# Work-weighted placement of the maximum pass beside the attention steps, spread-out background loads in the attention phase, and a reordered residual load in the router phase

A Trainium2 kernel in raw Bass, reviewed for correctness before it was run.

## The reference

~~~python
import numpy as np
import jax
import jax.numpy as jnp
def _softmax(x, axis=-1):
    return jax.nn.softmax(x, axis=axis)
def _gelu(x):
    return jax.nn.gelu(x, approximate=True)
def _silu(x):
    return jax.nn.silu(x)
def _sigmoid(x):
    return jax.nn.sigmoid(x)
def _layernorm(x, axis=-1, eps=1e-05):
    m = jnp.mean(x, axis=axis, keepdims=True)
    v = jnp.var(x, axis=axis, keepdims=True)
    return (x - m) / jnp.sqrt(v + eps)
def _scatter_add(tgt, idx, src, axis=0):
    return tgt.at[idx].add(src)
def _segment_sum(src, seg, n):
    return jax.ops.segment_sum(src, seg, n)
kernel_name = 'mk_seq_preln_d1_jaxref_r4_4ca510'
def setup_inputs(seed: int=0):
    np.random.seed(seed)
    _w = jnp.asarray
    def _L0_attn_setup():
        import jax, jax.numpy as jnp
        import numpy as np
        NUM_HEADS = 16
        HIDDEN = 256
        HEAD_DIM = HIDDEN // NUM_HEADS
        GROUP_SIZE = 64
        def _attention(q, k, v, head_dim):
            scores = jnp.einsum('bghqd,bghkd->bghqk', q, k) / head_dim ** 0.5
            w = jax.nn.softmax(scores, axis=-1)
            return jnp.einsum('bghqk,bghkd->bghqd', w, v)
        key = jax.random.key(seed)
        k1, k2, k3 = jax.random.split(key, 3)
        hidden_states = jax.random.normal(k1, (2, 2048, HIDDEN), dtype=jnp.float32)
        w_qkv = jax.random.normal(k2, (3 * HIDDEN, HIDDEN), dtype=jnp.float32) * 0.02
        b_qkv = jax.random.normal(k3, (3 * HIDDEN,), dtype=jnp.float32) * 0.02
        return {'hidden_states': hidden_states, 'w_qkv': w_qkv, 'b_qkv': b_qkv}
    _L0_attn_in = _L0_attn_setup()
    def _L0_ffn_setup():
        import jax, jax.numpy as jnp
        import numpy as np
        EPS = 1e-05
        def _layernorm(x, w, b):
            mu = jnp.mean(x, axis=-1, keepdims=True)
            var = jnp.mean((x - mu) ** 2, axis=-1, keepdims=True)
            return (x - mu) * jax.lax.rsqrt(var + EPS) * w + b
        def _rope_tables(T, D, base=10000.0):
            inv_freq = 1.0 / base ** (jnp.arange(0, D, 2, dtype=jnp.float32) / D)
            t = jnp.arange(T, dtype=jnp.float32)
            freqs = jnp.einsum('i,j->ij', t, inv_freq)
            emb = jnp.concatenate([freqs, freqs], axis=-1)
            return (jnp.cos(emb), jnp.sin(emb))
        def _rotate_half(x):
            x1, x2 = (x[..., :x.shape[-1] // 2], x[..., x.shape[-1] // 2:])
            return jnp.concatenate([-x2, x1], axis=-1)
        def _attn(x, ln_w, ln_b, conv_w, attn_w, proj_w, n_head):
            B, T, C = x.shape
            D = C // n_head
            h = _layernorm(x, ln_w, ln_b)
            hc = jnp.transpose(h, (0, 2, 1))
            hc = jnp.pad(hc, ((0, 0), (0, 0), (2, 0)))
            hc = jax.lax.conv_general_dilated(hc, conv_w, window_strides=(1,), padding='VALID', dimension_numbers=('NCH', 'OIH', 'NCH'), feature_group_count=C)
            h = jnp.transpose(hc, (0, 2, 1))
            qkv = h @ attn_w
            q, k, v = jnp.split(qkv, 3, axis=-1)
            q = q.reshape(B, T, n_head, D)
            k = k.reshape(B, T, n_head, D)
            v = v.reshape(B, T, n_head, D)
            cos, sin = _rope_tables(T, D)
            cos = cos[None, :, None, :]
            sin = sin[None, :, None, :]
            q = q * cos + _rotate_half(q) * sin
            k = k * cos + _rotate_half(k) * sin
            scores = jnp.einsum('bqhd,bkhd->bhqk', q, k) / jnp.sqrt(jnp.float32(D))
            causal = jnp.tril(jnp.ones((T, T), dtype=bool))
            scores = jnp.where(causal, scores, jnp.float32(-1e+30))
            p = jax.nn.softmax(scores, axis=-1)
            y = jnp.einsum('bhqk,bkhd->bqhd', p, v).reshape(B, T, C)
            return y @ proj_w
        def _moe(x, ln_w, ln_b, router_w, expert_wv, expert_proj):
            h = _layernorm(x, ln_w, ln_b)
            logits = h @ router_w
            expert_idx = jnp.argmax(logits, axis=-1)
            E = router_w.shape[-1]
            out = jnp.zeros_like(x)
            for e in range(E):
                gv = h @ expert_wv[e]
                gate_raw, value = jnp.split(gv, 2, axis=-1)
                y = gate_raw * jax.nn.sigmoid(gate_raw) * value @ expert_proj[e]
                out = out + jnp.where((expert_idx == e)[..., None], y, 0.0)
            return out
        C, H, E, B, T = (256, 16, 4, 4, 256)
        Dff = 4 * C
        key = jax.random.key(seed)
        ks = jax.random.split(key, 8)
        s = 0.02
        return {'x': jax.random.normal(ks[0], (B, T, C), dtype=jnp.float32), 'ln1_w': jnp.ones((C,), jnp.float32), 'ln1_b': jnp.zeros((C,), jnp.float32), 'ln2_w': jnp.ones((C,), jnp.float32), 'ln2_b': jnp.zeros((C,), jnp.float32), 'conv_w': jax.random.normal(ks[1], (C, 1, 3), dtype=jnp.float32) * 0.1, 'attn_w': jax.random.normal(ks[2], (C, 3 * C), dtype=jnp.float32) * s, 'proj_w': jax.random.normal(ks[3], (C, C), dtype=jnp.float32) * s, 'router_w': jax.random.normal(ks[4], (C, E), dtype=jnp.float32) * s, 'expert_wv': jax.random.normal(ks[5], (E, C, 2 * Dff), dtype=jnp.float32) * s, 'expert_proj': jax.random.normal(ks[6], (E, Dff, C), dtype=jnp.float32) * s}
    _L0_ffn_in = _L0_ffn_setup()
    _d = {'L0_attn_hidden_states': _L0_attn_in['hidden_states'], 'L0_attn_w_qkv': _L0_attn_in['w_qkv'], 'L0_attn_b_qkv': _L0_attn_in['b_qkv'], 'L0_ffn_ln1_w': _L0_ffn_in['ln1_w'], 'L0_ffn_ln1_b': _L0_ffn_in['ln1_b'], 'L0_ffn_ln2_w': _L0_ffn_in['ln2_w'], 'L0_ffn_ln2_b': _L0_ffn_in['ln2_b'], 'L0_ffn_conv_w': _L0_ffn_in['conv_w'], 'L0_ffn_attn_w': _L0_ffn_in['attn_w'], 'L0_ffn_proj_w': _L0_ffn_in['proj_w'], 'L0_ffn_router_w': _L0_ffn_in['router_w'], 'L0_ffn_expert_wv': _L0_ffn_in['expert_wv'], 'L0_ffn_expert_proj': _L0_ffn_in['expert_proj']}
    _x0 = _d['L0_attn_hidden_states']
    _d['L0_attn_hidden_states'] = jax.random.normal(jax.random.fold_in(jax.random.key(seed), 1), (2, 2048, 256), dtype=_x0.dtype)
    del _x0
    return _d
def reference(L0_attn_hidden_states, L0_attn_w_qkv, L0_attn_b_qkv, L0_ffn_ln1_w, L0_ffn_ln1_b, L0_ffn_ln2_w, L0_ffn_ln2_b, L0_ffn_conv_w, L0_ffn_attn_w, L0_ffn_proj_w, L0_ffn_router_w, L0_ffn_expert_wv, L0_ffn_expert_proj):
    def _L0_attn_ref(hidden_states, w_qkv, b_qkv):
        import jax, jax.numpy as jnp
        import numpy as np
        NUM_HEADS = 16
        HIDDEN = 256
        HEAD_DIM = HIDDEN // NUM_HEADS
        GROUP_SIZE = 64
        def _attention(q, k, v, head_dim):
            scores = jnp.einsum('bghqd,bghkd->bghqk', q, k) / head_dim ** 0.5
            w = jax.nn.softmax(scores, axis=-1)
            return jnp.einsum('bghqk,bghkd->bghqd', w, v)
        b, n, _ = hidden_states.shape
        h, d, G = (NUM_HEADS, HEAD_DIM, GROUP_SIZE)
        ng = n // G
        half = G // 2
        qkv = hidden_states @ w_qkv.T + b_qkv
        qkv = qkv.reshape(b, n, 3, h, d).transpose(2, 0, 3, 1, 4)
        q, k, v = (qkv[0], qkv[1], qkv[2])
        def grp(x):
            return x.reshape(b, h, ng, G, d).transpose(0, 2, 1, 3, 4)
        q, k, v = (grp(q), grp(k), grp(v))
        q1, q2 = (q[:, :, :, :half], q[:, :, :, half:])
        k1, k2 = (k[:, :, :, :half], k[:, :, :, half:])
        v1, v2 = (v[:, :, :, :half], v[:, :, :, half:])
        q2 = jnp.roll(q2, -half, axis=2)
        k2 = jnp.roll(k2, -half, axis=2)
        v2 = jnp.roll(v2, -half, axis=2)
        out1 = _attention(q1, k1, v1, d)
        out2 = _attention(q2, k2, v2, d)
        out = jnp.concatenate([out1, out2], axis=3)
        out = jnp.concatenate([out[:, :, :, :half], jnp.roll(out[:, :, :, half:], half, axis=2)], axis=3)
        out = out.transpose(0, 2, 1, 3, 4).reshape(b, n, h * d)
        return out
    def _L0_ffn_ref(x, ln1_w, ln1_b, ln2_w, ln2_b, conv_w, attn_w, proj_w, router_w, expert_wv, expert_proj):
        import jax, jax.numpy as jnp
        import numpy as np
        EPS = 1e-05
        def _layernorm(x, w, b):
            mu = jnp.mean(x, axis=-1, keepdims=True)
            var = jnp.mean((x - mu) ** 2, axis=-1, keepdims=True)
            return (x - mu) * jax.lax.rsqrt(var + EPS) * w + b
        def _rope_tables(T, D, base=10000.0):
            inv_freq = 1.0 / base ** (jnp.arange(0, D, 2, dtype=jnp.float32) / D)
            t = jnp.arange(T, dtype=jnp.float32)
            freqs = jnp.einsum('i,j->ij', t, inv_freq)
            emb = jnp.concatenate([freqs, freqs], axis=-1)
            return (jnp.cos(emb), jnp.sin(emb))
        def _rotate_half(x):
            x1, x2 = (x[..., :x.shape[-1] // 2], x[..., x.shape[-1] // 2:])
            return jnp.concatenate([-x2, x1], axis=-1)
        def _attn(x, ln_w, ln_b, conv_w, attn_w, proj_w, n_head):
            B, T, C = x.shape
            D = C // n_head
            h = _layernorm(x, ln_w, ln_b)
            hc = jnp.transpose(h, (0, 2, 1))
            hc = jnp.pad(hc, ((0, 0), (0, 0), (2, 0)))
            hc = jax.lax.conv_general_dilated(hc, conv_w, window_strides=(1,), padding='VALID', dimension_numbers=('NCH', 'OIH', 'NCH'), feature_group_count=C)
            h = jnp.transpose(hc, (0, 2, 1))
            qkv = h @ attn_w
            q, k, v = jnp.split(qkv, 3, axis=-1)
            q = q.reshape(B, T, n_head, D)
            k = k.reshape(B, T, n_head, D)
            v = v.reshape(B, T, n_head, D)
            cos, sin = _rope_tables(T, D)
            cos = cos[None, :, None, :]
            sin = sin[None, :, None, :]
            q = q * cos + _rotate_half(q) * sin
            k = k * cos + _rotate_half(k) * sin
            scores = jnp.einsum('bqhd,bkhd->bhqk', q, k) / jnp.sqrt(jnp.float32(D))
            causal = jnp.tril(jnp.ones((T, T), dtype=bool))
            scores = jnp.where(causal, scores, jnp.float32(-1e+30))
            p = jax.nn.softmax(scores, axis=-1)
            y = jnp.einsum('bhqk,bkhd->bqhd', p, v).reshape(B, T, C)
            return y @ proj_w
        def _moe(x, ln_w, ln_b, router_w, expert_wv, expert_proj):
            h = _layernorm(x, ln_w, ln_b)
            logits = h @ router_w
            expert_idx = jnp.argmax(logits, axis=-1)
            E = router_w.shape[-1]
            out = jnp.zeros_like(x)
            for e in range(E):
                gv = h @ expert_wv[e]
                gate_raw, value = jnp.split(gv, 2, axis=-1)
                y = gate_raw * jax.nn.sigmoid(gate_raw) * value @ expert_proj[e]
                out = out + jnp.where((expert_idx == e)[..., None], y, 0.0)
            return out
        n_head = 16
        x = x + _attn(x, ln1_w, ln1_b, conv_w, attn_w, proj_w, n_head)
        x = x + _moe(x, ln2_w, ln2_b, router_w, expert_wv, expert_proj)
        return x
    x = L0_attn_hidden_states
    x = x + _L0_attn_ref(_layernorm(x, axis=-1), L0_attn_w_qkv, L0_attn_b_qkv)
    x = x + _L0_ffn_ref(_layernorm(x, axis=-1), L0_ffn_ln1_w, L0_ffn_ln1_b, L0_ffn_ln2_w, L0_ffn_ln2_b, L0_ffn_conv_w, L0_ffn_attn_w, L0_ffn_proj_w, L0_ffn_router_w, L0_ffn_expert_wv, L0_ffn_expert_proj)
    return x
_drawn_inputs = setup_inputs
def setup_inputs(seed=0):
    import zlib
    import numpy as np
    out = dict(_drawn_inputs(seed))
    spreads = {'L0_ffn_ln1_w': (1.0, 0.6),
     'L0_ffn_ln1_b': (0.0, 0.8),
     'L0_ffn_ln2_w': (1.0, 0.6),
     'L0_ffn_ln2_b': (0.0, 0.8)}
    factors = {'L0_ffn_conv_w': 8.0,
     'L0_ffn_attn_w': 8.0,
     'L0_ffn_proj_w': 8.0,
     'L0_ffn_router_w': 3.443,
     'L0_ffn_expert_wv': 2.947,
     'L0_ffn_expert_proj': 2.955}
    for name, (base, spread) in spreads.items():
        noise = np.random.default_rng([zlib.crc32(name.encode()), seed]).standard_normal(out[name].shape)
        drawn = base * np.exp(spread * noise) if base else spread * noise
        out[name] = jnp.asarray(drawn.astype(out[name].dtype))
    for name, factor in factors.items():
        out[name] = (out[name] * factor).astype(out[name].dtype)
    return out
~~~

## The kernel before

This version passed the check below.

Parts that the change does not touch are left out, as marked.

~~~python
import concourse.bass as bass
from concourse import mybir
from contextlib import ExitStack
FP32 = mybir.dt.float32
BF16 = mybir.dt.bfloat16
ALU = mybir.AluOpType
ACT = mybir.ActivationFunctionType
AX = mybir.AxisListType
B = 2
T = 2048
C = 256
P = 128
NT = T // P
CH = C // P
H = 16
D = C // H
HG = 4
NG = H // HG
QC = 512
NC = T // QC
TC = QC // P
NTERM = 6
VW = D + 1
NP = 12
HD = 32
ONES2 = 1.0019378662109375
E4 = 4
F = 4 * C
NE = B * NT + E4 - 1
EPS = 1e-5
LEAD_A = 27
LEAD_B = 21
TERMS = [[0, 0, 1, 1, 0, 2], [0, 1, 0, 1, 2, 0]]
NMAX = 4
HALF_ROWS = NMAX * D
FIRST_ROW = [0, HALF_ROWS]
REST_ROW = [HALF_ROWS, 0]
M_ROW = [HALF_ROWS + (NTERM - NMAX) * D, (NTERM - NMAX) * D]
ROWS = [M_ROW[0] + 1, P]
N = B * NT
XW = 2 * C + 1
class Phase:
    def __init__(self, nc, ctx, tag):
        self.nc, self.ctx, self.tag = nc, ctx, tag
    def sb(self, name, shape, dt):
        return self.ctx.enter_context(self.nc.sbuf_tensor(name + self.tag, shape, dt))
    def sem(self, name):
        return self.ctx.enter_context(self.nc.semaphore(name + self.tag))
def project_phase(nc, PS, V, causal, src, add, w_dram, bias, ln_w, ln_b, conv_w, rope_c, rope_s, identf, identb,
                  pt, x_out, h_out):
    ctx = ExitStack()
    with ctx:
        ph = Phase(nc, ctx, "PB" if causal else "PA")
        sb, sem = ph.sb, ph.sem
        W = sb("W", [P, CH, 3 * C], FP32)
        X = sb("X", [P, N, C], FP32)
# ... lines 57 to 61 left out
        PB = sb("PB", [P, 2, 12, QC], BF16)
        IDF = sb("IDF", [P, P], FP32)
        IDB = sb("IDB", [P, P], BF16)
# ... lines 65 to 69 left out
        if causal:
            AD = sb("AD", [P, N, C], FP32)
# ... lines 72 to 74 left out
            RC = sb("RC", [P, NT, 2, D], FP32)
            RS = sb("RS", [P, NT, 2, D], FP32)
            LW = sb("LW", [P, CH], FP32)
            LB = sb("LB", [P, CH], FP32)
            CW = sb("CW", [P, CH, 3], FP32)
        else:
            BI = sb("BI", [P, 3 * C], FP32)
            BQ = sb("BQ", [P, C], FP32)
# ... lines 83 to 111 left out
        AHEAD = 2
        LQ = 6 if causal else 2
        LP = LQ + 3
        NSTAT = 2 if causal else 1
        STAT = NC + 2
        N_CONST = 16 * (8 if causal else 4)
        block = ctx.enter_context(nc.Block())
        @block.sync
        def _(sp):
            for b in range(B):
                for c in range(NC):
                    t = slice(TC * c, TC * (c + 1))
                    sp.dma_start(X[:, NT * b + TC * c:NT * b + TC * (c + 1), :], src(b)[:, t, :])\
                      .then_inc(rows[NC if b else c], 16)
                    if causal:
                        sp.dma_start(AD[:, NT * b + TC * c:NT * b + TC * (c + 1), :], add(b)[:, t, :])\
                          .then_inc(rows[NC if b else c], 16)
            if causal:
                for b in range(B):
# ... lines 131 to 145 left out
        def _(pool):
# ... lines 147 to 149 left out
            if causal:
                for k in range(B * NC):
                    t = slice(TC * k, TC * (k + 1))
                    if k < NC:
                        pool.wait_ge(rows[k], 32)
                    elif k == NC:
                        pool.wait_ge(rows[NC], 32 * NC)
                    pool.tensor_tensor(X[:, t, :], X[:, t, :], AD[:, t, :], ALU.add).then_inc(sum_ready, 1)
            def total(n):
# ... lines 159 to 238 left out
        def _(dve):
# ... lines 240 to 244 left out
            def statistics(b, j):
                k, j = divmod(j, STAT)
                t = slice(NT * b, NT * (b + 1))
                if j < NC:
                    if k == 0:
                        if causal:
                            dve.wait_ge(sum_ready, NC * b + j + 1)
                        elif b == 0:
                            dve.wait_ge(rows[j], 16)
                        else:
                            dve.wait_ge(rows[NC], 16 * NC)
                    for i in range(NT * b + TC * j, NT * b + TC * (j + 1)):
                        last = dve.bn_stats(st[:, i, :], (AD if k else X)[:, i, :])
# ... lines 258 to 263 left out
                else:
                    dve.wait_ge(sd_ready, NSTAT * b + k + 1)
                    link(dve.reciprocal(rs[:, t], sd[:, t]))
                    if causal and k == 0:
                        for n in range(NT * b, NT * (b + 1)):
                            last = dve.tensor_scalar(AD[:, n, :], X[:, n, :], mv[:, n, 0:1], rs[:, n:n + 1],
# ... lines 270 to 277 left out
            def convolve(k):
                b, q = divmod(k, NC)
                dve.wait_ge(ht_ready, TC * (k + 1))
                if k >= 2:
                    dve.wait_ge(qkv_done, TC * (k - 1))
                for tap in range(3):
                    for c in range(CH):
                        dst = hc[:, k % 2, c, :]
                        past = hT[:, c, b, q * QC + tap:(q + 1) * QC + tap]
                        if tap == 0:
                            last = dve.tensor_scalar(dst, past, CW[:, c, 0:1], None, ALU.mult)
                        else:
                            last = dve.scalar_tensor_tensor(out=dst, in0=past, scalar=CW[:, c, tap:tap + 1], in1=dst,
                                                            op0=ALU.mult, op1=ALU.add)
                    if tap < 2:
                        link(last)
                last.then_inc(hc_ready, 1)
            def rotate(n):
# ... lines 296 to 298 left out
                if causal:
# ... lines 300 to 305 left out
                    for lo in (0, half):
                        hi = half - lo
                        dve.tensor_tensor(rb4[:, :, :, lo:lo + half], s4[:, :, :, hi:hi + half],
                                          RS[:, i, :, lo:lo + half].unsqueeze(2).broadcast_to([P, 2, H, half]), ALU.mult)
                    dve.tensor_tensor(ra4, s4, RC[:, i, :, :].unsqueeze(2).broadcast_to([P, 2, H, D]), ALU.mult)\
                       .then_inc(ro_ready, 1)
                else:
# ... lines 313 to 319 left out
            def parts_out(n):
                k, i = divmod(n, TC)
                dve.wait_ge(pt_done, n + 1)
                if k >= 2:
# ... lines 324 to 331 left out
            for s in range(-AHEAD, N + LP):
                if 0 <= s < NSTAT * STAT:
                    statistics(1, s)
                if s + AHEAD < N:
                    normalise(s + AHEAD)
                if causal and s % TC == 0 and 0 < s <= N:
                    convolve(s // TC - 1)
                if 0 <= s - LQ < N:
# ... lines 340 to 343 left out
        def _(pe):
# ... lines 345 to 351 left out
            def project(n):
                k, i = divmod(n, TC)
                if causal:
                    pe.wait_ge(hc_ready, k + 1)
# ... lines 356 to 361 left out
                def rows_of(c):
                    if causal:
                        return hc[:, k % 2, c, i * P:(i + 1) * P]
                    return hT[:, c, n // NT, 2 + (n % NT) * P:2 + (n % NT + 1) * P]
                for c in range(CH):
                    pe.matmul(pQ[n % 2], rows_of(c), W[:, c, 0:2 * C], start=(c == 0), stop=(c == CH - 1))
# ... lines 368 to 370 left out
            def transpose_parts(n):
# ... lines 372 to 375 left out
                for k in range(12):
                    a, f = divmod(k, 4)
                    last = pe.transpose(pP[k // 6][:, k % 6, :], parts[:, n % 4, a, f * P:(f + 1) * P], IDB[:, :])
                last.then_inc(pt_done, 1)
            pe.wait_ge(consts, N_CONST)
            pe.wait_ge(zeroed, 2)
            for s in range(N + LP):
                if s < N:
                    transpose_rows(s)
                if 0 <= s - LQ < N:
                    project(s - LQ)
                if 0 <= s - LP < N:
                    transpose_parts(s - LP)
def attend_phase(nc, PS, V, causal, pt, mask_q, mask_k, identf, identb, m_dram, y_out, early=(), cleared=None):
    ctx = ExitStack()
    with ctx:
        ph = Phase(nc, ctx, "TB" if causal else "TA")
        sb, sem = ph.sb, ph.sem
        GG = B * NG
        E = HG if causal else 1
        if causal:
            STEPS = [(c, kt, max(0, kt - TC * c) * P) for c in range(NC) for kt in range(TC * (c + 1))]
        else:
            STEPS = [(c, TC * c + i, i * P) for c in range(NC) for i in range(TC)]
        NS = len(STEPS)
        START = [min(s for s in range(NS) if STEPS[s][0] == c) for c in range(NC)]
        LAST = [max(s for s in range(NS) if STEPS[s][0] == c) for c in range(NC)]
        PVLAG = 2
        LEAD = LEAD_B if causal else LEAD_A
        NPAR = 2 if causal else 3
        MC = 1 if causal else NC
        MT = TC * MC
        SC = 1 if causal else NC
        NY = 4 if causal else 2
        if causal:
            PAIRS = [[(i, k, p) for i in range(TC) for k in range(c + 1) for p in range(HG // 2)] for c in range(NC)]
        else:
            PAIRS = [[(i, 0, 0) for i in range(0, TC, 2)] for c in range(NC)]
        beside = {}
        for g in range(GG):
            for c in range(NC):
                size = LAST[c] + 1 - START[c]
                at = NS * g + START[c] - LEAD
                for k, pair in enumerate(PAIRS[c]):
                    beside.setdefault(at + (k + 1) * size // len(PAIRS[c]), []).append(("scores", g, c, pair))
                if (c + 1) % MC == 0:
                    beside.setdefault(at + size + 1, []).append(("maxima", g, c, None))
                beside.setdefault(NS * g + LAST[c] + PVLAG + 2, []).append(("results", g, c, None))
        FIRST, END = min(beside), max(beside) + 1
        order = [item for s in range(FIRST, END) for item in beside.get(s, ())]
        bank, n = {}, 0
        for item in order:
            bank[item] = n
            n += 2 if item[0] == "scores" else 1
        stk = sb("stk", [P, NPAR, 2, HG, T], BF16)
        PR = sb("PR", [P, NP, QC], FP32)
        OT = sb("OT", [P, 2, QC], FP32)
        YO = sb("YO", [P, NY, TC * SC, HG * D], FP32)
        IDF = sb("IDF", [P, P], FP32)
        IDB = sb("IDB", [P, P], BF16)
        ZB = sb("ZB", [P, QC], BF16)
        ZR = sb("ZR", [P, XW], FP32)
        MQ = sb("MQ", [P, HG * P], BF16)
        MK = sb("MK", [P, HG * P], BF16)
        mx = sb("mx", [P, 2, HG * MT, NC if causal else 1], FP32)
        mm = sb("mm", [P, HG * MT], FP32)
        nmb = sb("nmb", [P, 2, HG * MT], BF16)
        nmr = sb("nmr", [HG * MT, 2, P], BF16)
        rden = sb("rden", [P, TC, HG], FP32)
        pM = [PS[:, i, :] for i in range(4)]
        pS = [PS[:, i, :] for i in (4, 5, 6)]
        pO = PS[:, 7, :]
        consts = sem("consts")
        zeroed = sem("zeroed")
        zr_ready = sem("zr_ready") if early else None
        dch = sem("dch")
        stk_loaded = [sem(f"stk_loaded{i}") for i in range(NPAR)]
        m_put = sem("m_put")
        m_got = sem("m_got")
        nm_ready = sem("nm_ready")
        nmr_ready = sem("nmr_ready")
        m_stored = sem("m_stored")
        m_loaded = sem("m_loaded")
        s_done = sem("s_done")
        e_done = sem("e_done")
        pv_done = sem("pv_done")
        ot_ready = sem("ot_ready")
        y_ready = sem("y_ready")
        y_stored = [sem(f"y_stored{i}") for i in range(NY)]
        early_done = sem("early_done") if early else None
        N_LOAD = 2 * NTERM * 2
        N_STORE = 1 if causal else HG
        block = ctx.enter_context(nc.Block())
        @block.sync
        def _(sp):
            def load_stacks(g):
                b, hg = divmod(g, NG)
                half, r0 = divmod(hg * HG * D, P)
                if g >= NPAR:
                    sp.wait_ge(s_done, E * NS * (g - NPAR + 1))
                for a in range(2):
                    for n in range(NTERM):
                        rows = pt[b, 4 * TERMS[a][n] + 2 * a + half, r0:r0 + HG * D, :]\
                            .rearrange("(j x d) t -> x d j t", x=2, d=D)
                        for x in range(2):
                            r = FIRST_ROW[x] + n * D if n < NMAX else REST_ROW[x] + (n - NMAX) * D
                            sp.dma_start(stk[r:r + D, g % NPAR, a, x::2, :], rows[x]).then_inc(stk_loaded[g % NPAR], 16)
            sp.dma_start(IDB[:, :], identb).then_inc(consts, 16)
            sp.dma_start(MQ[:, :], mask_q).then_inc(consts, 16)
            load_stacks(0)
            sp.dma_start(MK[:, :], mask_k).then_inc(consts, 16)
            sp.dma_start(IDF[:, :], identf).then_inc(consts, 16)
            for g in range(1, NPAR):
                load_stacks(g)
            for dst, rows in early:
                sp.dma_start(dst, rows).then_inc(early_done, 16)
            if cleared is not None:
                zero_row = ZR[:, :].unsqueeze(1).broadcast_to([P, NE, XW])
                sp.wait_ge(zr_ready, 1)
                sp.dma_start(cleared, zero_row).then_inc(early_done, 16)
            for n in range(NC * GG):
                g, c = divmod(n, NC)
                if c == NC - 1 and g + NPAR < GG:
                    load_stacks(g + NPAR)
                if (c + 1) % SC == 0:
                    sp.wait_ge(y_ready, n + 1)
                    k = n // SC
                    for j in range(N_STORE):
                        w = HG * D // N_STORE
                        sp.dma_start(y_out(g // NG, g % NG, c, j), YO[:, k % NY, :, j * w:(j + 1) * w])\
                          .then_inc(y_stored[k % NY], 16)
            if early:
                sp.wait_ge(early_done, 16 * (len(early) + 1))
            for i in range(NY):
                sp.wait_ge(y_stored[i], 16 * N_STORE * (NC * GG // SC // NY))
        @block.gpsimd
        def _(pool):
            pool.memset(ZB[:, :], 0.0).then_inc(zeroed, 1)
            odd = slice(M_ROW[1], HALF_ROWS)
            view = stk[:, :, :, :, :].rearrange("p g a j t -> p (g a j t)").bitcast(FP32)\
                .rearrange("p (g a j t) -> p g a j t", g=NPAR, a=2, j=HG)
            pool.wait_ge(zeroed, 1)
            for g in range(NPAR):
                pool.memset(view[odd, g, :, 1::2, :], 0.0).then_inc(zeroed, 1)
                pool.wait_ge(zeroed, 2 + 3 * g)
                for x in range(2):
                    pool.memset(view[M_ROW[x]:M_ROW[x] + 1, g, 1, x::2, :], ONES2).then_inc(zeroed, 1)
                    pool.wait_ge(zeroed, 3 + 3 * g + x)
            if cleared is not None:
                pool.memset(ZR[:, :], 0.0).then_inc(zr_ready, 1)
            for n in range(NC * GG // MC):
                g, c = divmod(n, NC // MC)
                pool.wait_ge(nmr_ready, n + 1)
                pool.dma_start(m_dram[n], nmr[:, n % 2, :]).then_inc(m_stored, 16)
                if g >= NPAR:
                    pool.wait_ge(s_done, E * NS * (g - NPAR + 1))
                pool.wait_ge(m_stored, 16 * (n + 1))
                m = m_dram[n].rearrange("(j x i) s -> x j (i s)", x=2, i=MT)
                for x in range(2):
                    pool.dma_start(stk[M_ROW[x]:M_ROW[x] + 1, g % NPAR, 0, x::2, c * MC * QC:(c + 1) * MC * QC],
                                   m[x].unsqueeze(0)).then_inc(m_loaded, 16)
        @block.scalar
        def _(act):
            act.wait_ge(zeroed, 1)
            for s in range(NS * GG + PVLAG + 2):
                for e in range(E):
                    if s < NS * GG:
                        off = STEPS[s % NS][2] if causal else 0
                        n = E * s + e
                        act.wait_ge(s_done, n + 1)
                        if n >= NP:
                            act.wait_ge(pv_done, (n - NP) // E + 1)
                        act.activation(PR[:, n % NP, off:QC], pS[n % 3][:, off:QC], ACT.Exp).then_inc(e_done, 1)
                    if e == 0:
                        g, r = divmod(s - PVLAG - 1, NS)
                        if r in LAST and g >= 0:
                            n = NC * g + LAST.index(r)
                            act.wait_ge(pv_done, NS * g + r + 1)
                            if n >= 2:
                                act.wait_ge(m_got, bank["results", (n - 2) // NC, (n - 2) % NC, None] + 1)
                            act.activation(OT[:, n % 2, :], pO, ACT.Copy).then_inc(ot_ready, 1)
        @block.vector
        def _(dve):
            chain = [0]
            def link(ins):
                chain[0] += 1
                ins.then_inc(dch, 1)
                dve.wait_ge(dch, chain[0])
            def take_scores(g, c, pair, n):
                i, k, p = pair
                par = (NC * g + c) // MC % 2
                for x in range(2):
                    dve.wait_ge(m_put, n + x + 1)
                    s = pM[(n + x) % 4]
                    if causal:
                        w = min(QC, P * (TC * c + i + 1) - QC * k)
                        dve.reduce_max(mx[:, par, TC * (2 * p + x) + i, k:k + 1], s[:, 0:w], AX.X).then_inc(m_got, 1)
                    else:
                        i += TC * c if x == 0 else 0
                        dst = mx[:, par, :, 0].rearrange("p (j x i) -> p x i j", x=2, i=MT)[:, x, i:i + 2, :]
                        dve.reduce_max(dst, s.rearrange("p (i j k) -> p i j k", i=2, j=2), AX.X).then_inc(m_got, 1)
            def take_maxima(g, c, n):
                dve.wait_ge(m_put, n + 1)
# ... lines 579 to 583 left out
                dve.sem_inc(m_got, 1)
            def maxima(g, c, n):
                q = (NC * g + c) // MC
                dve.wait_ge(m_got, n)
# ... lines 588 to 593 left out
            def take_results(g, c, n):
# ... lines 595 to 598 left out
                k = q // SC
                if k >= NY and q % SC == 0:
                    dve.wait_ge(y_stored[k % NY], 16 * N_STORE * (k // NY))
                yo = YO[:, k % NY, q % SC * TC:(q % SC + 1) * TC, :]
                dve.tensor_tensor(yo.rearrange("p i (j d) -> p i j d", j=HG), x[:, :, :, 0:D],
                                  rden[:, :, :].unsqueeze(3).broadcast_to([P, TC, HG, D]), ALU.mult).then_inc(y_ready, 1)
                dve.wait_ge(y_ready, q + 1)
                dve.sem_inc(m_got, 1)
            left = {}
            for kind, g, c, pair in order:
                if kind == "scores":
                    left[g, c] = left.get((g, c), 0) + 1
            for item in order:
                kind, g, c, pair = item
                if kind == "scores":
                    take_scores(g, c, pair, bank[item])
                    left[g, c] -= 1
                    if not left[g, c] and (c + 1) % MC == 0:
                        maxima(g, c, bank[item] + 2)
                elif kind == "maxima":
                    take_maxima(g, c, bank[item])
                else:
                    take_results(g, c, bank[item])
        @block.tensor
        def _(pe):
            def score_max(g, c, pair, n):
                i, k, p = pair
                if n >= 3:
                    pe.wait_ge(m_got, n - 2)
                out = [pM[(n + x) % 4] for x in range(2)]
                if causal:
                    qt = TC * c + i
                    w = min(QC, P * (qt + 1) - QC * k)
                    diagonal = k == c
                    for x in range(2):
                        r = slice(FIRST_ROW[x], FIRST_ROW[x] + HALF_ROWS)
                        j = 2 * p + x
                        last = pe.matmul(out[x][:, 0:w], stk[r, g % NPAR, 0, j, qt * P:(qt + 1) * P],
                                         stk[r, g % NPAR, 1, j, k * QC:k * QC + w], start=True, stop=not diagonal)
                        if not diagonal:
                            last.then_inc(m_put, 1)
# ... lines 640 to 642 left out
                else:
                    for x in range(2):
                        pe.matmul(out[x], IDB[:, :], MQ[:, :], start=True, stop=False)
                    for k in range(4):
                        t, jj = divmod(k, 2)
                        qt = TC * c + i + t
                        for x in range(2):
# ... lines 650 to 655 left out
            def transposes(kind, g, c, n):
                q = NC * g + c
                if n >= 4:
                    pe.wait_ge(m_got, n - 3)
                if kind == "maxima":
                    k = q // MC
                    pe.wait_ge(nm_ready, k + 1)
# ... lines 663 to 668 left out
            def score(s, e):
                g, r = divmod(s, NS)
                c, kt, off = STEPS[r]
                n = E * s + e
                if e == 0 and r in START and c % MC == 0:
                    pe.wait_ge(m_loaded, 32 * ((NC * g + c) // MC + 1))
                    if g < NPAR and c == 0:
                        pe.wait_ge(zeroed, 1 + 3 * (g + 1))
                if n >= 3:
                    pe.wait_ge(e_done, n - 2)
                o = pS[n % 3]
                if causal:
                    rows = slice(0, ROWS[e % 2])
                    last = pe.matmul(o[:, off:QC], stk[rows, g % NPAR, 1, e, kt * P:(kt + 1) * P],
                                     stk[rows, g % NPAR, 0, e, c * QC + off:(c + 1) * QC], start=True, stop=kt < TC * c)
                    if kt >= TC * c:
                        last = pe.matmul(o[:, off:off + P], IDB[:, :], MK[:, 0:P], start=False, stop=True)
                else:
                    pe.matmul(o, IDB[:, :], MK[:, :], start=True, stop=False)
                    for j in range(HG):
                        rows = slice(0, ROWS[j % 2])
                        last = pe.matmul(o[:, j * P:(j + 1) * P], stk[rows, g % NPAR, 1, j, kt * P:(kt + 1) * P],
                                         stk[rows, g % NPAR, 0, j, kt * P:(kt + 1) * P], start=False, stop=j == HG - 1)
                last.then_inc(s_done, 1)
            def weigh(s):
                g, r = divmod(s, NS)
                b, hg = divmod(g, NG)
                c, kt, off = STEPS[r]
                pe.wait_ge(e_done, E * (s + 1))
                if r in START:
                    pe.wait_ge(ot_ready, NC * g + c)
                for j in range(HG):
                    if causal:
                        pr = PR[:, (E * s + j) % NP, off:QC]
                        o = pO[HD * j:HD * j + VW, off:QC]
                        first, end = kt == 0, r == LAST[c]
                    else:
                        pr = PR[:, s % NP, j * P:(j + 1) * P]
                        o = pO[HD * j:HD * j + VW, off:off + P]
                        first, end = True, True
                    last = pe.matmul(o, V[:, NT * b + kt, HG * hg + j, :], pr, start=first, stop=end)
                last.then_inc(pv_done, 1)
            pe.wait_ge(consts, 64)
            pe.wait_ge(zeroed, 1)
            pe.matmul(pO, ZB[:, 0:P], ZB[:, :], start=True, stop=True)
            loaded = set()
            for s in range(FIRST, max(END, NS * GG + PVLAG)):
                items = list(beside.get(s, ()))
                for e in range(E):
                    if 0 <= s < NS * GG:
                        score(s, e)
                    if e == min(1, E - 1) and 0 <= s - PVLAG < NS * GG:
                        weigh(s - PVLAG)
                    take = (len(items) + E - 1 - e) // (E - e)
                    for item in items[:take]:
                        kind, g, c, pair = item
                        if kind == "scores":
                            if g not in loaded:
                                loaded.add(g)
                                pe.wait_ge(stk_loaded[g % NPAR], 16 * N_LOAD * (g // NPAR + 1))
                            score_max(g, c, pair, bank[item])
                        else:
                            transposes(kind, g, c, bank[item])
                    items = items[take:]
def router_phase(nc, PS, mem, yB, y0d, x1d, projw, rw, ln2w, ln2b, identf):
    ctx = ExitStack()
    with ctx:
        ph = Phase(nc, ctx, "C")
        sb, sem = ph.sb, ph.sem
        RES, H2, LG = mem.RES, mem.H2, mem.LG
        PW = sb("PW", [P, CH, C], FP32)
        RW = sb("RW", [P, CH, E4], FP32)
        LNW = sb("LNW", [P, C], FP32)
        LNB = sb("LNB", [P, C], FP32)
        YY = sb("YY", [P, N, C], FP32)
        NR = 4
        yT = sb("yT", [P, NR, CH, P], FP32)
        hh = sb("hh", [P, NR, C], FP32)
        hw = sb("hw", [P, NR, C], FP32)
        st = sb("st", [P, N, 6], FP32)
        mv = sb("mv", [P, N, 2], FP32)
        ve = sb("ve", [P, N], FP32)
        sd = sb("sd", [P, N], FP32)
        rs = sb("rs", [P, N], FP32)
        pT = [PS[:, i, 0:C].rearrange("p (c t) -> p c t", c=CH) for i in (0, 1, 2, 3)]
        pP = [PS[:, i, 0:C] for i in (4, 5)]
        pL = PS[:, 6, 0:N * E4]
        NL = N // TC
        consts = sem("consts")
        y_loaded = [sem(f"y_loaded{i}") for i in range(NL)]
        y0_loaded = [sem(f"y0_loaded{i}") for i in range(NL)]
        x1_loaded = sem("x1_loaded")
        t_done = sem("t_done")
        T_ready = sem("T_ready")
        p_done = sem("p_done")
        dch = sem("dch")
        y1_ready = sem("y1_ready")
        sd_ready = sem("sd_ready")
        var_ready = sem("var_ready")
        hn_ready = sem("hn_ready")
        hw_ready = sem("hw_ready")
        res_ready = sem("res_ready")
        h_ready = sem("h_ready")
        l_done = sem("l_done")
        l_ready = sem("l_ready")
        block = ctx.enter_context(nc.Block())
        @block.sync
        def _(sp):
            sp.dma_start(mem.IDF[:, :], identf).then_inc(consts, 16)
            sp.dma_start(PW[:, :, :], projw).then_inc(consts, 16)
            for k in range(NL + 1):
                if k < NL:
                    t = slice(TC * k, TC * (k + 1))
                    sp.dma_start(YY[:, t, :], yB[:, t, :]).then_inc(y_loaded[k], 16)
                if k:
                    t = slice(TC * (k - 1), TC * k)
                    sp.dma_start(RES[:, t, :], y0d[:, t, :]).then_inc(y0_loaded[k - 1], 16)
            sp.wait_ge(x1_loaded, 16)
            for dst, s in mem.loads:
                sp.dma_start(dst, s).then_inc(mem.loaded, 16)
        @block.gpsimd
        def _(pool):
            pool.wait_ge(consts, 80)
            for n in range(N):
                pool.wait_ge(res_ready, n + 1)
                pool.wait_ge(hw_ready, n + 1)
                pool.tensor_tensor(H2[:, n, :], hw[:, n % NR, :], LNB[:, :], ALU.add).then_inc(h_ready, 1)
        @block.scalar
        def _(act):
            act.dma_start(RW[:, :, :], rw).then_inc(consts, 16)
            act.dma_start(LNW[:, :], ln2w).then_inc(consts, 16)
            act.dma_start(LNB[:, :], ln2b).then_inc(consts, 16)
            act.wait_ge(y0_loaded[NL - 3], 16)
            act.dma_start(H2[:, :, :], x1d).then_inc(x1_loaded, 16)
            for n in range(2 * N):
                if n == N:
                    act.wait_ge(var_ready, 1)
                    act.activation(sd[:, :], ve[:, :], ACT.Sqrt).then_inc(sd_ready, 1)
                act.wait_ge(t_done, n + 1)
                if n >= NR:
                    if n - NR < N:
                        act.wait_ge(p_done, n - NR + 1)
                    else:
                        act.wait_ge(l_done, n - NR - N + 1)
                act.activation(yT[:, n % NR, :, :], pT[n % NR], ACT.Copy).then_inc(T_ready, 1)
        @block.vector
        def _(dve):
            chain = [0]
            def link(ins):
                chain[0] += 1
                ins.then_inc(dch, 1)
                dve.wait_ge(dch, chain[0])
            dve.wait_ge(consts, 80)
            for n in range(N + 1):
                if n < N:
                    dve.wait_ge(p_done, n + 1)
                    dve.wait_ge(y0_loaded[n // TC], 16)
                    dve.tensor_tensor(RES[:, n, :], pP[n % 2], RES[:, n, :], ALU.add).then_inc(y1_ready, 1)
                if n:
                    dve.wait_ge(y1_ready, n)
                    last = dve.bn_stats(st[:, n - 1, :], RES[:, n - 1, :])
            link(last)
            for n in range(N):
                last = dve.bn_aggr(mv[:, n, :], st[:, n, :])
            link(last)
            dve.tensor_scalar(ve[:, :], mv[:, :, 1], EPS, None, ALU.add).then_inc(var_ready, 1)
            dve.wait_ge(sd_ready, 1)
            link(dve.reciprocal(rs[:, :], sd[:, :]))
            dve.wait_ge(x1_loaded, 16)
            for n in range(N + 1):
                if n < N:
                    if n >= NR:
                        dve.wait_ge(hw_ready, n - NR + 1)
                    dve.tensor_scalar(hh[:, n % NR, :], RES[:, n, :], mv[:, n, 0:1], rs[:, n:n + 1], ALU.subtract, ALU.mult)\
                       .then_inc(hn_ready, 1)
                if n:
                    m = n - 1
                    dve.wait_ge(hn_ready, m + 1)
                    dve.tensor_tensor(RES[:, m, :], RES[:, m, :], H2[:, m, :], ALU.add).then_inc(res_ready, 1)
                    if m >= NR:
                        dve.wait_ge(h_ready, m - NR + 1)
# ... lines 850 to 854 left out
        def _(pe):
            def transposes(n):
                m = n % N
                src = YY if n < N else H2
                if n < N:
                    pe.wait_ge(y_loaded[n // TC], 16)
# ... lines 861 to 880 left out
            LAG = 2
# ... lines 882 to 891 left out
def expert_phase(nc, PS, mem, wp, xs_dram, xs_tiles, out):
    ctx = ExitStack()
    with ctx:
        ph = Phase(nc, ctx, "D")
        sb, sem = ph.sb, ph.sem
        XR, LG, WV = mem.XR, mem.LG, mem.WV
        WP = sb("WP", [P, E4 * F * C // P], FP32)
# ... lines 899 to 912 left out
        slot = sb("slot", [P, N], mybir.dt.uint32)
        cmp_ = sb("cmp_", [1, NE, E4 - 1], FP32)
        eidf = sb("eidf", [1, NE], FP32)
        eid = sb("eid", [1, NE], mybir.dt.int32)
        NX = 3
        xs = sb("xs", [P, NX, XW], FP32)
        xT = sb("xT", [P, 2, CH, P], FP32)
        sg = sb("sg", [P, F], FP32)
        u = sb("u", [P, F], FP32)
        uT = sb("uT", [P, 2, F // P, P], FP32)
        yo = sb("yo", [P, 2, C], FP32)
        dst = sb("dst", [P, 2], mybir.dt.uint32)
        pG = PS[:, 0:4, :].rearrange("p a b -> p (a b)")
        pU = PS[:, 4:6, :].rearrange("p a (b t) -> p (a b) t", t=P)
# ... lines 927 to 952 left out
        def _(sp):
            for e in range(E4):
                step = F * C // P
                sp.dma_start(WP[:, e * step:(e + 1) * step].rearrange("p (f n) -> p f n", n=C), wp[e]).then_inc(wp_loaded, 16)
            sp.wait_ge(scattered, 16 * N)
            for j in range(NE):
# ... lines 959 to 964 left out
        def _(pool):
# ... lines 966 to 975 left out
            for i in range(2):
                pool.wait_ge(o_stored[i], 16 * ((NE - i + 1) // 2))
        @block.scalar
        def _(act):
# ... lines 980 to 989 left out
        def _(dve):
# ... lines 991 to 999 left out
            link(dve.reduce_max(mxl[:, :], ge[:, :, :], AX.X))
            dve.tensor_tensor(ohT, ge[:, :, :], mxl[:, :].unsqueeze(2).broadcast_to([P, N, E4]), ALU.is_equal).then_inc(oh_ready, 1)
            dve.wait_ge(cnt_done, 1)
            link(dve.tensor_copy(tot2, pB))
# ... lines 1004 to 1027 left out
            def y_out(j):
                dve.wait_ge(d_done, j + 1)
                dve.wait_ge(xs_loaded[j % NX], 16 * (j // NX + 1))
                if j >= 2:
                    dve.wait_ge(o_stored[j % 2], 16 * (j // 2))
                dve.tensor_tensor(dst[:, j % 2:j % 2 + 1], xs[:, j % NX, 2 * C:XW], mem.SLOT[:, j:j + 1], ALU.add).then_inc(dst_ready, 1)
                dve.tensor_tensor(yo[:, j % 2, :], pD, xs[:, j % NX, C:2 * C], ALU.add).then_inc(yo_ready, 1)
            xT_out(0)
# ... lines 1036 to 1103 left out
class Memory:
    pass
def expert_layer(nc, PS, WV, yB, y0d, x1d, projw, rw, ln2w, ln2b, wp, rank, reset, lower, tiles, one, tok, slots, identf, xs_rows, out, o_stored):
    ctx = ExitStack()
    with ctx:
# ... lines 1109 to 1133 left out
def build(nc, x, wA, bA, ln1w, ln1b, cw, wB, ropec, ropes, mqk, mkq, bqk, identf, identb, projw, rw, ln2w, ln2b, wv, wp,
          rank, reset, lower, tiles, one, tok, slots, ptA, ptB, mA, mB, att, x1d, y0d, yB, xs, out):
    with ExitStack() as ctx:
        PS = ctx.enter_context(nc.psum_tensor("PS", [P, 8, QC], FP32))
        o_stored = [ctx.enter_context(nc.semaphore(f"o_stored{i}")) for i in range(2)]
# ... lines 1139 to 1143 left out
        with nc.sbuf_tensor("V", [P, N, H, VW], FP32) as V:
# ... lines 1145 to 1148 left out
            WV = ctx.enter_context(nc.sbuf_tensor("WV", [P, E4 * CH * 2 * F], FP32, side="right"))
# ... lines 1150 to 1154 left out
def kernel(**inputs):
# ... lines 1156 to 1178 left out
    arrays = {
# ... lines 1180 to 1186 left out
        "mqk": np.tile(qk_mask, (1, HG)).astype(bf), "mkq": np.tile(qk_mask.T, (1, HG)).astype(bf),
        "bqk": np.tile(block_mask, (1, HG)).astype(bf),
# ... lines 1189 to 1205 left out
    args = [nc.dram_tensor(k + "_dram", a.shape, mybir.dt.from_np(a.dtype), kind="ExternalInput").ap() for k, a in arrays.items()]
    for k in ("ptA", "ptB"):
        args.append(nc.dram_tensor(k + "_dram", (B, 12, P, T), BF16, kind="Internal").ap())
    for k, n in (("mA", 1), ("mB", NC)):
        args.append(nc.dram_tensor(k + "_dram", (B * NG * n, HG * NT // n, P), BF16, kind="Internal").ap())
    for k, rows in (("att", B * T), ("x1d", B * T), ("y0d", B * T), ("yB", B * T), ("xs", NE * P)):
        args.append(nc.dram_tensor(k + "_dram", (rows, XW if k == "xs" else C), FP32, kind="Internal").ap())
    o = nc.dram_tensor("out_dram", (B * T, C), FP32, kind="ExternalOutput").ap()
# ... lines 1214 to 1218 left out
~~~

## The change

The score-maximum matmuls that run ahead of each attention step are now placed by estimated matmul work (columns plus a fixed cost) rather than by step count, so the tensor engine's load is even under the causal triangle. The expert-weight loads and the clearing of the dispatch buffer no longer go out in one burst. They are issued one per output chunk, with the clear cut into five pieces. In the router phase the residual load moves from the scalar queue to the end of the sync queue's row loads, and the sync engine no longer waits for it before loading the expert constants.

~~~diff
--- before.py
+++ after.py
@@ -411,16 +411,26 @@
             PAIRS = [[(i, k, p) for i in range(TC) for k in range(c + 1) for p in range(HG // 2)] for c in range(NC)]
         else:
             PAIRS = [[(i, 0, 0) for i in range(0, TC, 2)] for c in range(NC)]
         beside = {}
+        def width(c, pair):
+            i, k, p = pair
+            return min(QC, P * (TC * c + i + 1) - QC * k) if causal else QC
+        FIXED = 64
+        work = [0]
+        for c, kt, off in STEPS:
+            work.append(work[-1] + (QC - off if causal else QC) + FIXED)
+        units = sum(width(c, pair) + FIXED for c in range(NC) for pair in PAIRS[c])
+        done = 0
         for g in range(GG):
             for c in range(NC):
-                size = LAST[c] + 1 - START[c]
-                at = NS * g + START[c] - LEAD
-                for k, pair in enumerate(PAIRS[c]):
-                    beside.setdefault(at + (k + 1) * size // len(PAIRS[c]), []).append(("scores", g, c, pair))
+                for pair in PAIRS[c]:
+                    done += width(c, pair) + FIXED
+                    turn, rest = divmod(done * work[-1] / units - LEAD * work[-1] / NS, work[-1])
+                    at = NS * int(turn) + max(s for s in range(NS) if work[s] <= rest)
+                    beside.setdefault(at, []).append(("scores", g, c, pair))
                 if (c + 1) % MC == 0:
-                    beside.setdefault(at + size + 1, []).append(("maxima", g, c, None))
+                    beside.setdefault(at + 1, []).append(("maxima", g, c, None))
                 beside.setdefault(NS * g + LAST[c] + PVLAG + 2, []).append(("results", g, c, None))
         FIRST, END = min(beside), max(beside) + 1
         order = [item for s in range(FIRST, END) for item in beside.get(s, ())]
         bank, n = {}, 0
@@ -486,16 +496,20 @@
             sp.dma_start(MK[:, :], mask_k).then_inc(consts, 16)
             sp.dma_start(IDF[:, :], identf).then_inc(consts, 16)
             for g in range(1, NPAR):
                 load_stacks(g)
-            for dst, rows in early:
-                sp.dma_start(dst, rows).then_inc(early_done, 16)
+            later = list(early)
             if cleared is not None:
-                zero_row = ZR[:, :].unsqueeze(1).broadcast_to([P, NE, XW])
+                step = NE // 5
+                later += [(cleared[:, i:i + step, :], ZR[:, :].unsqueeze(1).broadcast_to([P, step, XW]))
+                          for i in range(0, NE, step)]
                 sp.wait_ge(zr_ready, 1)
-                sp.dma_start(cleared, zero_row).then_inc(early_done, 16)
+            N_EARLY = len(later)
             for n in range(NC * GG):
                 g, c = divmod(n, NC)
+                if n and c < NC - 1 and later:
+                    dst, rows = later.pop(0)
+                    sp.dma_start(dst, rows).then_inc(early_done, 16)
                 if c == NC - 1 and g + NPAR < GG:
                     load_stacks(g + NPAR)
                 if (c + 1) % SC == 0:
                     sp.wait_ge(y_ready, n + 1)
@@ -504,9 +518,9 @@
                         w = HG * D // N_STORE
                         sp.dma_start(y_out(g // NG, g % NG, c, j), YO[:, k % NY, :, j * w:(j + 1) * w])\
                           .then_inc(y_stored[k % NY], 16)
             if early:
-                sp.wait_ge(early_done, 16 * (len(early) + 1))
+                sp.wait_ge(early_done, 16 * N_EARLY)
             for i in range(NY):
                 sp.wait_ge(y_stored[i], 16 * N_STORE * (NC * GG // SC // NY))
         @block.gpsimd
         def _(pool):
@@ -782,9 +796,9 @@
                     sp.dma_start(YY[:, t, :], yB[:, t, :]).then_inc(y_loaded[k], 16)
                 if k:
                     t = slice(TC * (k - 1), TC * k)
                     sp.dma_start(RES[:, t, :], y0d[:, t, :]).then_inc(y0_loaded[k - 1], 16)
-            sp.wait_ge(x1_loaded, 16)
+            sp.dma_start(H2[:, :, :], x1d).then_inc(x1_loaded, 16)
             for dst, s in mem.loads:
                 sp.dma_start(dst, s).then_inc(mem.loaded, 16)
         @block.gpsimd
         def _(pool):
@@ -797,10 +811,8 @@
         def _(act):
             act.dma_start(RW[:, :, :], rw).then_inc(consts, 16)
             act.dma_start(LNW[:, :], ln2w).then_inc(consts, 16)
             act.dma_start(LNB[:, :], ln2b).then_inc(consts, 16)
-            act.wait_ge(y0_loaded[NL - 3], 16)
-            act.dma_start(H2[:, :, :], x1d).then_inc(x1_loaded, 16)
             for n in range(2 * N):
                 if n == N:
                     act.wait_ge(var_ready, 1)
                     act.activation(sd[:, :], ve[:, :], ACT.Sqrt).then_inc(sd_ready, 1)
~~~

## The check

The check is the build for the chip, then a run in the instruction-level simulator with its race detector on. The run must end, and the outputs must be finite and agree with the reference within bounds. The ways it can end:

A. it passes
B. a data race: two accesses to the same memory (SBUF, PSUM or DRAM) that nothing orders, a PSUM bank conflict among them
C. a semaphore race: a wait that different increments can meet, or an increment or clear that is not ordered with a wait and can change what the wait sees
D. deadlock or hang: instructions wait on each other for ever, whether the build finds the cycle, the simulator stops, or the run times out
E. NaN or inf turns up in an output or on the way
F. wrong values: finite, but they differ from the reference by more than the check allows
G. a read of memory that was never written or still holds another tile's data, or an access out of bounds
H. the build refuses the kernel: no space, an operand or instruction that the hardware rules do not allow, or a check of the builder such as low-precision accumulation
I. the chip stops the program with an error

## The review, before the run

**Maximum-pass placement, causal phase (first risk: deadlock).** `score` waits `m_loaded` at each START, so the tensor engine must issue maxima(g,c) first.
- NS = 40 and `work[-1]` = 19968, with `work` at START equal to 0, 1536, 5376, 11520.
- `units` is 3072+7680+12288+16896 = 39936, exactly twice the work. The last pair of each c therefore lands at 1536, 5376, 11520 or 19968, minus 10483.2.
- Last pairs fall at steps 40g-18, 40g-11, 40g+2 and 40g+19. Maxima fall at 40g-17, 40g-10, 40g+3 and 40g+20.
- The scores that need them start at 40g, 40g+4, 40g+12 and 40g+24, so every maxima comes first. The tightest gap is four steps, the same as before.
- The residue always ends in .8, so float rounding cannot cross an integer entry of `work`. `divmod` floors negatives, and `at` is an int.

**Non-causal phase.** `work[-1]` is 9216 and `units` is 4608. Position is 576·(2(j+1)-27), which is exact in floats. Pairs fall at 16g-25 to 16g-11 and maxima at 16g-10, identical to the old schedule.

**Stack slots.** The first causal pair of group g is at 40(g-1)+19. `load_stacks(g)` waits `s_done` for groups up to g-2, which end before step 40(g-1). On SP it also follows `y_ready` for (g-2, 2), whose results item is at 40(g-2)+27. Both precede, so there is no cycle. Overwriting a slot still waits for scores that come after all of that group's maximum matmuls in PE order. The pool's `s_done` wait before loading the M row is met by the same count.

**Order and PSUM banks.** PE, DVE and ACT all use the one `order` and `bank`. `done` is monotone, so pairs stay in (g,c) order. Waits `m_got >= n-2` and `n-3` protect `pM[n % 4]` for any order. Step 40g+3 now holds both results(g-1,3) and maxima(g,2). Both engines take them in list order, one bank each.

**Double buffers `mx`, `nmb`.** Reuse by chunk q+2 needs maxima q consumed earlier. Maxima (g,3) at 40g+20 precedes the last pair of (g+1,1) at 40g+29, the closest case for `nmb`. `take_maxima` waits `m_put`, so PE has read `nmb`.

**ACT and `OT`.** The wait on `bank["results", ...]+1` names an item two chunks back, already issued.

**Background loads.** `NE // 5` = 7 gives chunks at 0, 7, 14, 21, 28, covering all 35 tiles. SP waits `zr_ready` before the loop, and the pool's memset of `ZR` depends only on its own earlier memsets. `early_done` is waited only at its full total, `16 * N_EARLY`, before the block ends, so `ZR`, `WV` and the dispatch buffer are settled before later phases.

The condition `n and c < NC - 1` holds 8·3-1 = 23 times. The hang case is more than 18 `early` entries, since undrained entries would leave the final wait unmet. The list is built in lines left out. `WV` holds four experts by two row halves, so 4 or 8 entries is natural, and even 16 fits. With `early=()` and `cleared=None` nothing is popped.

**Router load.** `H2` is loaded once by SP with `x1_loaded` +16. DVE waits 16 before `RES + H2`, the pool's write of `H2` waits `res_ready`, and the first N transposes read `YY`. The first-half ACT work never touches `H2`. `x1d` comes from an earlier block.

Dropping SP's wait lets `mem.loads` overlap the `H2` load. An overlapping destination would already have collided with the pool's later `H2` writes, which the old wait did not order against those loads. `consts` still totals 80.

**Numerics.** Operands, masks and accumulation groups are unchanged.

**Least trusted:** the `later.pop(0)` slots against the unseen length of `early`, then the unseen destinations in `mem.loads`.

A 91%, B 3%, C 1%, D 3%, E 0.3%, F 0.7%, G 0.5%, H 0.4%, I 0.1%.
Forecast: A.

## The result

The version passed the check.

## Which parts matter

Each of these was run through the same check:

- the change without its part at lines 786 to 786 (from `sp.wait_ge(x1_loaded, 16)`) of the kernel before: deadlocked ("DeadlockException: Deadlock detected! / simulate(): machine quiescent with 17 timeline(s) still parked — deadlock: /   core 0 I-22786: parked on SemWait { wait: SyncWait { sync_type: semaphore, id: 215, ant_name: Some("x1_loadedC"), wait_mode: sem_ge_imm, wait_value: Some(16), wait_reg: None }, receive_overhead_ns: 0 }")
- the change without its part at lines 801 to 802 (from `act.wait_ge(y0_loaded[NL - 3], 16)`) of the kernel before: failed with a data race ("RaceCondition: Single-core race (core 0) / WRITE(XRM) without proper synchronization with prior op WRITE(XRM) that updates x1_loadedC to 16, but this WRITE only waited on x1_loadedC >= 0. Both are SDMA packets (numbered per (queue, engine) ring, over the whole run, in the order their producers registered them): prior is packets on HWDGE queue of SP (qSPDynamicHW) engines 0,1,2,3,4,5,6,7,8,9,10,11,12,13,14,15 (#527 on engine 0); current is packets on HWDGE queue of Activation (qActDynamicHW) engines 0,1,2,3,4,5,6,7,8,9,10,11,12,13,14,15 (#15 on engine 0):")

## Why

**Maximum pass against the scores.** In the causal phase `score` waits `pe.wait_ge(m_loaded, 32 * ((NC * g + c) // MC + 1))` at each START. The same tensor queue must already have issued the transposes of that chunk's "maxima" item, or the engine would wait on its own later work.
- One turn has 40 steps and `work[-1]` = 19968. `units` = 3072 + 7680 + 12288 + 16896 = 39936, twice that, and the lead is 21·19968/40 = 10483.2.
- The maxima items therefore fall at 40g-17, 40g-10, 40g+3 and 40g+20. The scores start at 40g, 40g+4, 40g+12 and 40g+24.
- The smallest gap is four steps, as in the old schedule.
- `done` is a multiple of 64, so each position is a multiple of 32 plus 12.8, while every entry of `work` is a multiple of 64. No position sits on an entry of `work` where float rounding could move it.

In the non-causal phase the position is 576·(2(j+1)-27) for the j-th pair, which gives the old steps. A lead so short that maxima(g,3) fell past the START at 40g+24 would put the wait ahead of its own producer (not run).

**Banks.** `done` only grows, so pairs keep their (g,c) order. The vector engine walks `order`, the tensor engine walks the `beside` from which `order` is built, and both, like the scalar engine's wait, use the one `bank`. The counts `m_got >= n - 2` and `n - 3` hold for any such order.

**Background loads.** NE = 35 gives a `step` of 7 and five pieces that cover all tiles. The part `n and c < NC - 1` of the guard is true 8·3 - 1 = 23 times. Among the printed lines `early_done` is waited on once, at `16 * N_EARLY`, the sum of all these transfers. Eighteen entries of `early` fit beside the five pieces. One more would leave a transfer unissued and that final wait unmet (not run). The length of `early` is set in lines left out; that the run ended shows it fits.

**Router load.** Two runs bear directly on this part, and each restores one half of the old arrangement.
- With the old line `sp.wait_ge(x1_loaded, 16)` in place of the new load, nothing loads `H2`. Sync first issues its row loads and then waits. The scalar engine issues three constant loads and no longer loads `H2`. The vector engine also waits `dve.wait_ge(x1_loaded, 16)` before the loop that adds `H2`. No printed line increments the semaphore, and the tool reports a wait for `x1_loadedC` at 16 parked for ever. This is a missing producer, not a cycle. The message does not say whether the parked wait is sync's or the vector engine's.
- With the scalar engine's two lines kept, `H2` is loaded twice. Its load waits only for `y0_loaded[NL - 3]`, and nothing orders it against the sync load. The tool reports two writes to `XRM`, one from the SP queue and one from the Activation queue. That `XRM` is the memory behind `H2` is inferred from `x1_loadedC`; the allocation is left out.

So the load must exist, and a second one that nothing orders against it races. In the accepted version it is issued once. The vector engine's wait for 16 orders it before `RES[:, m, :] + H2[:, m, :]`, and the pool's rewrite of `H2` follows through `res_ready`.

**Dropped wait.** `mem.loads` may now overlap the `H2` load. The old wait ordered those loads after `x1_loaded`, but not against the pool's later writes of `H2`. A destination overlapping `H2` would have conflicted already, and the earlier version passed.

**Not settled.** No run left out the new schedule or the spread loads. Their safety rests on the counts above and on the pass. The destinations in `early` and `mem.loads` are not printed.

## On a chip

The pass does not show whether the even placement and the spread loads make the kernel faster, since no timing is shown. The page "DMA: Bandwidth & Descriptors" of the Trainium skill says transfers issued from several engines share the same 16 DMA engines, so moving the `H2` load to the sync queue adds no bandwidth by itself; its effect on a chip would have to be measured.

## The review in hindsight

The forecast of A was right. Two steps decided it: computing where each "maxima" item lands against each START, and counting 23 issue slots for the background list. The router argument also held: `H2` is "loaded once by SP with `x1_loaded` +16", and the two part-runs show that zero loads hang and two loads race.

Naming `later.pop(0)` as least trusted was reasonable, because the length of `early` lies in lines left out. One small gap: the double-buffer paragraph treats `mx` and `nmb` but not `nmr`, which the pool stores by DMA and which is also indexed by `n % 2`. Its reuse guard is not among the printed lines, and the run found no race there.

## What to carry to other kernels

When a load moves from one engine's queue to another, check both ends together: the old issue removed, the new one added, and every wait on its semaphore still met by the increments that remain. Here one half without the other gave a hang in one run and a two-queue write race in the other. When a transfer list is drained one entry per loop trip, count the trips that satisfy the guard and compare with the list length, because a final wait on the full total needs every entry issued. When producers are rescheduled by a formula, work out where the last producer of each chunk lands against the first consumer in the same engine's order.
